# A change to a kernel

A Trainium2 kernel in raw Bass. Each change is traced through the code before it is run; then its result is given, and at the end why.

## The inputs

From the reference program:

~~~python
kernel_name = 'mk_decoder_preln_d1_seqx_r8_6795c0'
~~~

The reference program's inputs, by name, type and shape:

~~~text
x: float32 [128, 64, 128]
ctx_1024: float32 [128, 64, 128]
mask_BxS2_if1: int32 [128, 64]
L0_attn_Wq: float32 [128, 128]
L0_attn_Wk: float32 [128, 128]
L0_attn_Wv: float32 [128, 128]
L0_attn_Wo: float32 [128, 128]
L0_ffn_ln_scale: float32 [128]
L0_ffn_ln_bias: float32 [128]
L0_ffn_gate_w: float32 [8, 128]
L0_ffn_Wg: float32 [8, 128, 256]
L0_ffn_Wu: float32 [8, 128, 256]
L0_ffn_Wd: float32 [8, 256, 128]
L0_ffn_sWg: float32 [128, 256]
L0_ffn_sWu: float32 [128, 256]
L0_ffn_sWd: float32 [256, 128]
~~~

## The kernel

This version passes the check below. Parts that the changes do not touch are left out, as marked.

~~~python
import numpy as np
import concourse.bass as bass
from concourse import mybir
from contextlib import ExitStack
F32 = mybir.dt.float32
BF16 = mybir.dt.bfloat16
F32R = mybir.dt.float32r
I32 = mybir.dt.int32
ALU = mybir.AluOpType
ACT = mybir.ActivationFunctionType
AX = mybir.AxisListType.X
P = 128
# ... lines 13 to 17 left out
GT = 4
GROUPS = TILES // GT
GS = GT * P // T
GN = GT * P
# ... lines 22 to 26 left out
E, INTER, TOP = 8, 256, 2
CH = INTER // P
# ... lines 29 to 71 left out
def on(g):
    return not isinstance(g, int) or 0 <= g < GROUPS
def since(g, first):
    return not isinstance(g, int) or g >= first
def decoder_block(nc, x, ctx, mask, wq, wk, wv, wo, ln_scale, ln_bias, gate_w, wg, wu, wd, swg, swu, swd,
# ... lines 77 to 79 left out
    with ExitStack() as stack:
# ... lines 81 to 99 left out
        shared_down_w = sb("shared_down_w", [P, CH, D])
        ones_row = sb("ones_row", [1, P], BF16)
        before = sb("before", [P, P], BF16)
# ... lines 103 to 111 left out
        a_rs = sb("a_rs", [P, GT])
        a_nm = sb("a_nm", [P, GT])
        a_xn = sb("a_xn", [P, GT, D])
        a_xnT = sb("a_xnT", [P, GN])
# ... lines 116 to 118 left out
        qT = sb("qT", [P, 2, GN])
        KQ = sb("KQ", [P, 2, 2, GS, C, T])
# ... lines 121 to 127 left out
        a_yT = sb("a_yT", [P, GN])
# ... lines 129 to 135 left out
        maskB = sb("maskB", [P, GN], I32)
        ctxT = sb("ctxT", [P, 2, GN])
        bias_row = sb("bias_row", [1, 2, GN], BF16)
# ... lines 139 to 152 left out
        c_xfT = sb("c_xfT", [P, GN])
# ... lines 154 to 156 left out
        c_sel = sb("c_sel", [P, GT, E], BF16)
        c_m = sb("c_m", [P, GT])
        c_best = sb("c_best", [P, TOP, GT])
        c_pos = sb("c_pos", [P, GT, E])
        c_hit = sb("c_hit", [P, TOP, GT, E])
        c_at = sb("c_at", [P, GT, TOP])
        c_idx = sb("c_idx", [P, 2, GT, TOP], I32)
        c_place = sb("c_place", [P, GT, TOP])
        c_base = sb("c_base", [P, E])
        pad = sb("pad", [P, ROW])
        tick = sb("tick", [P, 2])
        t_cnt = sb("t_cnt", [1, E])
        t_int = sb("t_int", [1, E], I32)
        t_nt = sb("t_nt", [1, E])
        t_sq = sb("t_sq", [1, E, E])
        t_end = sb("t_end", [1, E])
        t_ge = Kblk[0:1, :, :, :].rearrange("p m r n -> p (m r n)")[:, 0:TILE_MAX * E].rearrange("p (n e) -> p n e", e=E)
        t_e = sb("t_e", [1, TILE_MAX])
        t_st = sb("t_st", [1, TILE_MAX])
        t_pad = sb("t_pad", [1, E], I32)
        t_expert = sb("t_expert", [1, TILE_MAX], I32)
        t_row = sb("t_row", [1, TILE_MAX], I32)
        wup = KQ[:, :, :, :, :, :].rearrange("p a m b c n -> p (a m b c n)").rearrange("p (e m i) -> p e m i", e=E, m=2)
        wdn = Qblk[:, :, :, :].rearrange("p m r n -> p (m r n)").rearrange("p (e c d) -> p e c d", e=E, c=CH)
        s_sg = phi[:, :].rearrange("p (c n) -> p c n", c=CH)
        s_h = Vblk[:, :, :, :, :, :].rearrange("p m b r c e -> p (m b r c e)")[:, 0:2 * CH * GN]\
            .rearrange("p (m c n) -> p m c n", m=2, c=CH)
        WUP_N = E * 2 * INTER
        wup_hi = in_room_of("xfT", "wup_hi", [P, E, 2, INTER], F32R)
        wup_lo = in_room_of("KQ", "wup_lo", [P, E, 2, INTER], F32R)
        f_x = sb("f_x", [P, UNROLL, ROW])
        f_xT_hi = in_room_of("phi", "f_xT_hi", [P, 3, P], F32R)
        f_xT_lo = in_room_of("Ex", "f_xT_lo", [P, 3, P], F32R)
        f_sg, f_h, f_hT = (room[:, n * 3 * INTER:(n + 1) * 3 * INTER].rearrange("p (m i) -> p m i", i=INTER)
                           for room, n in ((qk[:, :], 0), (rot[:, :], 0), (Am[:, :, :].rearrange("p m n -> p (m n)"), 0)))
        f_y = sb("f_y", [P, UNROLL, D])
        y_in = Cblk[:, :, :, :, :, :, :].rearrange("p m b r c q e -> p (m b r c q e)")
        y_in2 = Kblk[:, :, :, :].rearrange("p m r n -> p (m r n)")
        names = """w_in x_in0 x_in1 x_in2 con_in s_in ffw_in set_z set_ps set_cp set_ps2 set_d
            a_st a_ag a_ve a_pw a_rsd a_xnd a_xnT_ps a_xnTd a_qk_ps a_qkd a_v_ps a_vd a_r2 a_r1 a_rt a_mn a_ex a_ph
            a_qT_ps a_qTd a_kT_ps a_kcd a_qb a_s a_am a_av a_dn a_rc a_yd a_yT_ps a_yTd a_o a_x1
            b_st b_ag b_ve b_pw b_rsd b_xnd b_qT_ps b_qcd b_in b_cT_ps b_cTd b_bi b_kb b_cb b_s b_mx b_mh
            b_e b_eT_ps b_eTd b_av b_rc b_yd b_x2
            c_st c_ag c_ve c_pw c_rsd c_xf c_cp c_v1 c_v2 c_ve2 c_rsd2 c_xfT_ps c_xfTd c_lg_ps c_ch c_lg c_ex c_seld
            c_ps c_posd c_hitd c_atd c_read c_idxd c_tick c_sc0 c_sc1
            t_ch t_done t_spare t_padded
            s_up s_si s_hd s_dn s_ac
            f_in0 f_in1 f_in2 f_in3 f_in4 f_in5 f_in6 f_in7 f_in8 f_in9 f_in10 f_in11 f_in12 f_in13 f_in14 f_xT_ps f_xTd f_xTl w_hi w_lo f_up f_si f_hd f_hT_ps f_hTd f_dn f_yd f_tick f_out0 f_out1 f_out2 f_out3 f_out4 f_out5 f_out6 f_out7 f_out8 f_out9 f_out10 f_out11 f_out12 f_out13 f_out14
            y_ld0 y_ld1 y_ld2 y_ld3 y_ad y_sum y_st""".split()
        S = {n: stack.enter_context(nc.semaphore(n)) for n in names}
        c_sc = [S["c_sc0"], S["c_sc1"]]
        f_in = [S[f"f_in{u}"] for u in range(UNROLL)]
        f_out = [S[f"f_out{u}"] for u in range(UNROLL)]
        y_ld = [S[f"y_ld{u}"] for u in range(Y_RING)]
        block = stack.enter_context(nc.Block())
        tok = x.rearrange("(t s) k d -> (s k) t d", s=2)
        tok_out = out.rearrange("(t s) k d -> (s k) t d", s=2)
        ctx_v = ctx.rearrange("b k d -> k b d")
        ctx_p = ctx.rearrange("(t s) k d -> (s k) t d", s=2)
        mixed_v = mixed.rearrange("(o t p) d -> o p t d", o=TOP, p=P)
        def group(i):
            return bass.ds(i * GT, GT)
        def steps(eng, step):
            first, last = BEHIND + 2, GROUPS - BEHIND
            for s in range(-3, first):
                step(s, s % 2)
            with eng.Fori(first, last - 1, 2) as s:
                step(s, 0)
                step(s + 1, 1)
            for s in range(last, GROUPS + BEHIND + 1):
                step(s, s % 2)
        def slot_of(g, k):
# ... lines 229 to 234 stand in the diff
            for u in range(UNROLL):
                slot(0, u)
            with eng.Fori(1, TURNS) as t:
                for u in range(UNROLL):
                    slot(t, u)
            for u in range(LAG):
                slot(TURNS, u)
        def tile_of(t, u, back):
            t, u = (t, u - back) if u >= back else (t - 1, u - back + UNROLL)
            return None if isinstance(t, int) and not 0 <= t < TURNS else (t, u)
        def is_first(t, u):
            return isinstance(t, int) and t == 0 and u == 0
        @block.sync
        def _(sp):
            sp.dma_start(con[:, :], consts).then_inc(S["con_in"], 16)
            for n, w in enumerate((wq, wk, wv, wo)):
                sp.dma_start(a_xn[:, n, :], w).then_inc(S["w_in"], 16)
            sp.dma_start(X[:, 0:GT, :], tok[:, 0:GT, :]).then_inc(S["x_in0"], 16)
            sp.dma_start(b_xn[0:E, 0, :], gate_w).then_inc(S["w_in"], 16)
            sp.dma_start(lnp[:, 0:1], ln_scale.rearrange("(d a) -> d a", a=1)).then_inc(S["w_in"], 16)
            sp.dma_start(lnp[:, 1:2], ln_bias.rearrange("(d a) -> d a", a=1)).then_inc(S["w_in"], 16)
            sp.dma_start(X[:, GT:X_FIRST, :], tok[:, GT:X_FIRST, :]).then_inc(S["x_in1"], 16)
            def load_ctx(j):
                sp.dma_start(ctxP[:, :, :], ctx_p[:, group(j), :]).then_inc(S["b_in"], 16)
                for half in range(2):
                    sp.dma_start(ctxD[half * T:(half + 1) * T, :, :],
                                 ctx_v[:, bass.ds(j * GS, GS), :]).then_inc(S["b_in"], 16)
                sp.dma_start(maskB[:, :], mask[bass.ds(j * GS, GS), :].rearrange("b k -> (b k)")
                             .rearrange("(o n) -> o n", o=1).to_broadcast([P, GN])).then_inc(S["b_in"], 16)
            load_ctx(0)
            sp.dma_start(X[:, X_FIRST:TILES, :], tok[:, X_FIRST:TILES, :]).then_inc(S["x_in2"], 16)
            for n, w in enumerate((swg, swu)):
                sp.dma_start(shared_up_w[:, n, :], w).then_inc(S["s_in"], 16)
            sp.dma_start(shared_down_w[:, :, :], swd.rearrange("(c i) d -> i c d", c=CH)).then_inc(S["s_in"], 16)
            sp.wait_ge(S["set_z"], 2)
            sp.wait_ge(S["set_d"], 2)
            sp.dma_start(routed[E * REGION:E * REGION + SPARE * P, :].rearrange("(n p) f -> p n f", p=P),
                         pad[:, :].rearrange("p (o f) -> p o f", o=1).to_broadcast([P, SPARE, ROW]))\
                .then_inc(S["t_spare"], 16)
            with sp.Fori(1, GROUPS) as j:
                sp.wait_ge(S["con_in"], 16)
                sp.wait_ge(S["b_cT_ps"], j)
                sp.wait_ge(S["b_cb"], 4 * j)
                sp.wait_ge(S["b_bi"], j)
                sp.wait_ge(S["b_cTd"], j)
                load_ctx(j)
            sp.wait_ge(S["a_s"], GS * GROUPS)
            sp.wait_ge(S["b_s"], GS * GROUPS)
            for n, w in enumerate((wg, wu)):
                sp.dma_start(wup[:, :, n, :], w.rearrange("e d i -> d e i")).then_inc(S["ffw_in"], 16)
            for c in range(CH):
                sp.dma_start(wdn[:, :, c, :],
                             wd[:, c * P:(c + 1) * P, :].rearrange("e i d -> i e d")).then_inc(S["ffw_in"], 16)
            sp.wait_ge(S["t_done"], 1)
            for e in range(E):
                at = sp.value_load(t_pad[0:1, e:e + 1], min_val=e * REGION, max_val=e * REGION + TOKENS)
                sp.dma_start(routed[bass.ds(at, P), :], pad[:, :]).then_inc(S["t_padded"], 16)
            sp.wait_ge(S["t_padded"], 16 * E)
            sp.wait_ge(S["t_spare"], 16)
            for m in range(2):
                sp.wait_ge(c_sc[m], 16 * GT * TOP * (GROUPS // 2))
            def load_tile(t, u):
                at = sp.value_load(t_row[0:1, bass.ds(t * UNROLL + u, 1)], min_val=0,
                                   max_val=E * REGION + (SPARE - 1) * P)
                if since(t, 1):
                    sp.wait_ge(f_out[u], 16 * t)
                sp.dma_start(f_x[:, u, :], routed[bass.ds(at, P), :]).then_inc(f_in[u], 16)
            for u in range(UNROLL):
                load_tile(0, u)
            with sp.Fori(1, TURNS) as t:
                for u in range(UNROLL):
                    load_tile(t, u)
            for u in range(UNROLL):
                sp.wait_ge(f_out[u], 16 * TURNS)
            def load_mixed(i, u):
                sp.dma_start(y_in[:, u * GN:(u + 1) * GN].rearrange("p (t d) -> p t d", t=GT),
                             mixed_v[0][:, group(i), :]).then_inc(y_ld[u], 16)
                sp.dma_start(y_in2[:, u * GN:(u + 1) * GN].rearrange("p (t d) -> p t d", t=GT),
# ... lines 313 to 320 left out
        def _(pe):
# ... lines 322 to 493 left out
                          start=True, stop=False, skip_group_check=True)
                for t in range(GT - 1):
                    later = GT - 1 - t
                    pe.matmul(bank[:, (t + 1) * E:GT * E], ones[:, :],
                              c_sel[:, t:t + 1, :].to_broadcast([P, later, E]), start=False, stop=False,
                              skip_group_check=True)
                for t in range(GT):
                    ins = pe.matmul(bank[:, GT * E:(GT + 1) * E], ones[:, :], c_sel[:, t, :], start=False,
                                    stop=(t == GT - 1), skip_group_check=True)
                ins.then_inc(S["c_ps"], 1)
            def s_up(i):
                if i == 0:
                    pe.wait_ge(S["s_in"], 3 * 16)
                    pe.wait_ge(S["a_yd"], GT * GROUPS)
                    pe.wait_ge(S["b_eTd"], GS * GROUPS)
                for c in range(CH):
                    if i:
                        pe.wait_ge(S["s_hd"], CH * i + c - 1)
                    for m in range(2):
                        ins = pe.matmul(banks[S_UP[c][m]][:, :], shared_up_w[:, m, c * P:(c + 1) * P],
                                        xfT[:, i * GN:(i + 1) * GN], start=True, stop=True)
                    ins.then_inc(S["s_up"], 1)
            def s_down(i):
                pe.wait_ge(S["s_hd"], CH * i + CH)
                if i >= 2:
                    pe.wait_ge(S["s_ac"], i - 1)
                else:
                    pe.wait_ge(S["b_yd"], 8 * GROUPS)
                for t in range(GT):
                    for c in range(CH):
                        ins = pe.matmul(banks[S_O[i % 2]][:, t * D:(t + 1) * D], s_h[:, i % 2, c, t * P:(t + 1) * P],
                                        shared_down_w[:, c, :], start=(c == 0), stop=(c == CH - 1))
                ins.then_inc(S["s_dn"], 1)
            def step(s, par):
                f, a, h, b, c, d = s + 1, s, s - 1, s - 2, s - 3, s - BEHIND
                odd = 1 - par
                for k in range(GS):
                    if k == 0 and on(h):
                        b_ctx_T(h, a)
                    if k == 0 and on(f):
                        a_norm_T(f, d)
                    if k == 1 and on(f):
                        a_project(f, h)
                    if k == 2 and on(f):
                        a_project_v(f)
                    if k == 2 and on(h):
                        a_out_T(h, f, d)
                    if k == 3 and on(h):
                        a_out(h, f)
                    if k == 4 and on(c):
                        c_norm_T(c, h, odd)
                    if k == 5 and on(f):
                        a_q_T(f, h, c)
                    if k == 7 and on(h):
                        b_norm_T(h, f)
                    if on(b):
                        b_scores(b, k, par)
                    last_b, n = slot_of(b, k - 1)
                    if on(last_b):
                        b_probs_T(last_b, n)
                    next_a, m = slot_of(a, k + 1)
                    if on(next_a):
                        a_scores(next_a, m, odd if m == 0 else par)
                    if on(a):
                        a_values_wait(a, k)
                    if on(last_b):
                        b_values_wait(last_b, n)
                    for r in range(R):
                        if on(a):
                            ins_a = a_values(k, par, r)
                        if on(last_b):
                            ins_b = b_values(n, par if k else odd, r)
                    if on(a):
# ... lines 567 to 573 stand in the diff
                    if k == 6 and on(c):
                        c_logits(c, f, d)
                    i = shared_of(s, k)
                    if i in range(GROUPS):
                        s_up(i)
                    if i in range(1, GROUPS + 1):
                        s_down(i - 1)
            steps(pe, step)
            pe.wait_ge(S["s_ac"], GROUPS)
            pe.wait_ge(S["ffw_in"], (2 + CH) * 16)
            pe.wait_ge(S["w_lo"], E)
            pe.wait_ge(S["t_done"], 1)
            def tile_T(t, u):
                n = t * UNROLL + u
                pe.wait_ge(f_in[u], 16 * t + 16)
                if not is_first(t, u):
                    pe.wait_ge(S["f_xTl"], n)
                pe.transpose(banks[F_X][:, 0:P], f_x[:, u, 0:D], ident).then_inc(S["f_xT_ps"], 1)
            def load_expert(t, u):
                at = t_expert[0:1, bass.ds(t * UNROLL + u, 1)]
                pe.reg_load(experts[u % E_RING], at)
            def expert_of(tile):
                return pe.snap(experts[tile[1] % E_RING], min_val=0, max_val=E - 1)
            def tile_up(t, u, e):
                pe.wait_ge(S["f_xTl"], t * UNROLL + u + 1)
                for n, (x_part, w_part) in enumerate(((f_xT_hi, wup_hi), (f_xT_lo, wup_hi), (f_xT_hi, wup_lo))):
                    ins = pe.matmul(banks[F_UP[u % 3]][:, :], x_part[:, u % 3, :],
                                    w_part[:, bass.ds(e, 1), :, :].rearrange("p o m i -> p (o m i)"),
                                    start=(n == 0), stop=(n == 2))
                ins.then_inc(S["f_up"], 1)
            def hidden_T(t, u):
                pe.wait_ge(S["f_hd"], t * UNROLL + u + 1)
                for c in range(CH):
                    ins = pe.transpose(banks[F_HT[u % 3]][:, c * P:(c + 1) * P],
                                       f_h[:, u % 3, c * P:(c + 1) * P], ident)
                ins.then_inc(S["f_hT_ps"], 1)
            def tile_down(t, u, e):
                n = t * UNROLL + u
                pe.wait_ge(S["f_hTd"], n + 1)
                if not is_first(t, u):
                    pe.wait_ge(S["f_yd"], n)
                for c in range(CH):
                    ins = pe.matmul(banks[F_O][:, 0:D], f_hT[:, u % 3, c * P:(c + 1) * P],
                                    wdn[:, bass.ds(e, 1), c, :].rearrange("p o d -> p (o d)"),
                                    start=(c == 0), stop=(c == CH - 1))
                ins.then_inc(S["f_dn"], 1)
            def slot(t, u):
                last, third = tile_of(t, u, 1), tile_of(t, u, LAG)
                if tile_of(t, u, 0):
                    tile_T(t, u)
                if last:
                    tile_up(*last, expert_of(last))
                if tile_of(t, u, 0):
                    load_expert(t, u)
                if third:
                    tile_down(*third, expert_of(third))
                if tile_of(t, u, 2):
                    hidden_T(*tile_of(t, u, 2))
            experts = [pe.alloc_register(f"expert{n}") for n in range(E_RING)]
            routed_slots(pe, slot)
        @block.scalar
        def _(act):
            act.wait_ge(S["set_ps"], 1)
            act.copy(wqkvT[:, :], banks[0][:, 0:3 * D]).then_inc(S["set_cp"], 1)
            act.copy(woT[:, :], banks[0][:, 3 * D:4 * D]).then_inc(S["set_cp"], 1)
            act.wait_ge(S["set_ps2"], 1)
            act.copy(gate_sum[:, :], banks[1][:, E:2 * E]).then_inc(S["set_cp"], 1)
            def halves_of(bank, c):
                return banks[bank][c * T:(c + 1) * T, :].rearrange("p (b n) -> p b n", n=T)
            def normalise(i, src, rs, nm, dst, s_rs, s_xn):
                act.wait_ge(s_rs, i + 1)
                for t in range(GT):
# ... lines 646 to 651 left out
                normalise(f, x_tile(f), a_rs, a_nm, lambda t: a_xn[:, t, :], S["a_rsd"], S["a_xnd"])
# ... lines 653 to 655 left out
            def a_qk_evac(f):
                if since(f, 1):
                    act.wait_ge(S["a_ph"], f)
                for m, bank in enumerate((FRONT1, FRONT0)):
                    act.wait_ge(S["a_qk_ps"], 2 * f + m + 1)
                    act.copy(qk[:, m * GN:(m + 1) * GN], banks[bank][:, :]).then_inc(S["a_qkd"], 1)
# ... lines 662 to 719 left out
            def c_norm_evac(c, par):
# ... lines 721 to 724 left out
                act.copy(xfT[:, bass.ds(c * GN, GN)], banks[FRONT1][:, :]).then_inc(S["c_xfTd"], 1)
# ... lines 726 to 731 left out
            def s_silu(i):
                for c in range(CH):
                    act.wait_ge(S["s_up"], i * CH + c + 1)
                    if i:
                        act.wait_ge(S["s_hd"], (i - 1) * CH + c + 1)
# ... lines 737 to 798 left out
                act.dma_start(tok_out[:, group(i), :], X[:, group(i), :]).then_inc(S["y_st"], 16)
        @block.gpsimd
        def _(pool):
            pool.memset(rot[:, 0:P], 1.0).then_inc(S["set_z"], 1)
            pool.memset(pad[:, :], 0.0).then_inc(S["set_z"], 1)
            pool.memset(ones_row[:, :], 1.0).then_inc(S["set_z"], 1)
            pool.memset(ones[:, :], 1.0).then_inc(S["set_z"], 1)
            pool.memset(minus_half[:, :], -0.5).then_inc(S["set_z"], 1)
            pool.memset(epsilon[:, :], LN_EPS).then_inc(S["set_z"], 1)
            pool.memset(Vblk[:, :, :, :, :, :], 0.0).then_inc(S["set_z"], 1)
            pool.memset(Cblk[:, :, :, :, :, :, :], 0.0).then_inc(S["set_z"], 1)
            pool.wait_ge(S["set_z"], SET_ZERO - 1)
            pool.wait_ge(S["con_in"], 16)
            for m in range(2):
                for c in range(C):
                    mark = halves[:, c:c + 1].rearrange("p (a o) -> p a o", o=1)
                    pool.tensor_copy(Vblk[:, m, :, :, c, DH], mark.to_broadcast([P, GS, R]))
                    for q in range(2):
                        mark = halves[:, q:q + 1].rearrange("p (a o) -> p a o", o=1)
                        ins = pool.tensor_copy(Cblk[:, m, :, :, c, q, DH], mark.to_broadcast([P, GS, R // 2]))
            ins.then_inc(S["set_z"], 1)
            def carry_wait(u):
                return pool.tensor_tensor(tick[:, u:u + 1], minus_half[:, 0:1], minus_half[:, 0:1], ALU.add)
            rows = row.rearrange("p (r o) -> p r o", o=1).to_broadcast([P, R, T])
            def rsqrt(i, rs, nm, s_ve, s_pw, s_rs):
                pool.wait_ge(s_ve, 2 * i + 2)
                pool.tensor_tensor(rs[:, :], rs[:, :], minus_half[:, :], ALU.pow).then_inc(s_pw, 1)
                pool.wait_ge(s_pw, i + 1)
                pool.tensor_tensor(nm[:, :], nm[:, :], rs[:, :], ALU.mult).then_inc(s_rs, 1)
            def c_variance(c):
                pool.wait_ge(S["c_rsd"], c + 1)
                pool.tensor_tensor(c_rs2[:, :], c_mv[:, :, 1], c_rs[:, :], ALU.mult).then_inc(S["c_v1"], 1)
                pool.wait_ge(S["c_v1"], c + 1)
                pool.tensor_tensor(c_rs2[:, :], c_rs2[:, :], c_rs[:, :], ALU.mult).then_inc(S["c_v2"], 1)
                pool.wait_ge(S["c_v2"], c + 1)
                pool.tensor_tensor(c_rs2[:, :], c_rs2[:, :], epsilon[:, :], ALU.add).then_inc(S["c_ve2"], 1)
                pool.wait_ge(S["c_ve2"], c + 1)
                pool.tensor_tensor(c_rs2[:, :], c_rs2[:, :], minus_half[:, :], ALU.pow).then_inc(S["c_rsd2"], 1)
            def build(dst, src, k):
                return pool.tensor_tensor(dst[:, k % RING, :, :], src[:, k * T:(k + 1) * T].rearrange("p (o n) -> p o n", o=1)
                                          .to_broadcast([P, R, T]), rows, ALU.mult)
            def a_block(g, k, par):
                if k == 0:
                    pool.wait_ge(S["a_qTd"], g + 1)
                if since(g, 1) or k >= RING:
                    pool.wait_ge(S["a_s"], GS * g + k - RING + 1)
                build(Qblk, qT[:, par, :], k).then_inc(S["a_qb"], 1)
            def b_block(g, k, par):
                if k == 0:
                    pool.wait_ge(S["b_cTd"], g + 1)
                if since(g, 1) or k >= RING:
                    pool.wait_ge(S["b_s"], GS * g + k - RING + 1)
                build(Kblk, ctxT[:, par, :], k).then_inc(S["b_kb"], 1)
            def a_rope(f):
                pool.wait_ge(S["a_qkd"], 2 * f + 2)
                if since(f, 1):
                    pool.wait_ge(S["a_kT_ps"], f)
                src = qk[:, :].rearrange("p (n s f) -> p n s f", s=2, f=HALF)
                dst = phi[:, :].rearrange("p (n s f) -> p n s f", s=2, f=HALF)
                for half in range(2):
                    pool.tensor_tensor(dst[:, :, half, :], src[:, :, 1 - half, :],
                                       sin.rearrange("p (o f) -> p o f", o=1).to_broadcast([P, GT * 2 * H, HALF]),
                                       ALU.mult).then_inc(S["a_r2"], 1)
            def c_scatter(d, par, t):
                if t == 0:
                    pool.wait_ge(S["c_idxd"], d + 1)
                    pool.wait_ge(S["c_cp"], d + 1)
                    pool.wait_ge(S["c_ch"], C_STEPS * d + C_STEPS)
                    if since(d, 1):
                        pool.wait_ge(S["c_tick"], d)
                    carry_wait(1).then_inc(S["c_tick"], 1)
                for n in range(TOP):
# ... lines 871 to 876 stand in the diff
                for k in range(GS):
                    if k < 5 and on(a):
                        a_block(a, k + 3, par)
                    if k == 6 and on(f):
                        a_block(f, 0, odd)
                    if k == 6 and on(h):
                        rsqrt(h, b_rs, b_nm, S["b_ve"], S["b_pw"], S["b_rsd"])
                    for n in {6: (1,), 7: (2,)}.get(k, ()):
                        if on(f):
                            a_block(f, n, odd)
                    g, n = slot_of(b, k + 3)
                    if on(g):
                        b_block(g, n, odd if n < 3 else par)
                    if k == 2 and on(f):
                        a_rope(f)
                    if k == 2 and on(c):
                        rsqrt(c, c_rs, c_nm, S["c_ve"], S["c_pw"], S["c_rsd"])
                    if k == 4 and on(c):
# ... lines 895 to 912 stand in the diff
                    pool.wait_ge(S["f_tick"], t * UNROLL + u)
                carry_wait(0).then_inc(S["f_tick"], 1)
                pool.indirect_dma_start(mixed[:, :],
                                        bass.IndirectOffsetOnAxis(ap=f_x[:, u, D + 1:D + 2].bitcast(I32), axis=0),
                                        f_y[:, u, :], None, bounds_check=TOP * TOKENS - 1, oob_is_err=False)\
                    .then_inc(f_out[u], 16)
            def slot(t, u):
                tile = tile_of(t, u, LAG)
                if tile:
                    tile_scatter(*tile)
            routed_slots(pool, slot)
        @block.vector
        def _(dve):
            dve.memset(KQ[:, :, :, :, :, :], 0.0).then_inc(S["set_d"], 1)
            dve.wait_ge(S["set_z"], 2)
            dve.memset(pad[:, D + 1:D + 2].bitcast(I32), NOWHERE).then_inc(S["set_d"], 1)
            dve.wait_ge(S["con_in"], 16)
            dve.tensor_copy(before[:, :], const("before")).then_inc(S["set_d"], 1)
            dve.tensor_copy(c_base[:, :], const("region")).then_inc(S["set_d"], 1)
            dve.tensor_copy(c_place[:, :, :].rearrange("p t n -> p (t n)"), const("place")).then_inc(S["set_d"], 1)
            dve.wait_ge(S["w_in"], 7 * 16)
            dve.wait_ge(S["set_ps"], 1)
            dve.tensor_scalar(gateT[:, :], banks[1][:, 0:E], lnp[:, 0:1], None, ALU.mult).then_inc(S["set_d"], 1)
            dve.tensor_scalar(rot[:, P:P + E], banks[1][:, 0:E], lnp[:, 1:2], None, ALU.mult).then_inc(S["set_d"], 1)
            dve.wait_ge(S["set_cp"], 3)
            def statistics(i, src, stat, mv, rs, nm, s_st, s_ag, s_ve, s_xn):
                for t in range(GT):
                    dve.bn_stats(stat[:, t, :], src(t)).then_inc(s_st, 1)
                dve.wait_ge(s_st, GT * i + GT)
                if since(i, 1):
                    dve.wait_ge(s_xn, GT * i)
                dve.memset(rs[:, :], LN_EPS)
                for t in range(GT):
                    dve.bn_aggr(mv[:, t, :], stat[:, t, :]).then_inc(s_ag, 1)
                dve.wait_ge(s_ag, GT * i + GT)
                dve.tensor_tensor(rs[:, :], rs[:, :], mv[:, :, 1], ALU.add).then_inc(s_ve, 1)
                dve.tensor_scalar(nm[:, :], mv[:, :, 0], -1.0, None, ALU.mult).then_inc(s_ve, 1)
            def x_tile(i):
                return lambda t: X[:, bass.ds(i * GT + t, 1), :].rearrange("p o d -> p (o d)")
            def a_statistics(f):
                dve.wait_ge(S["x_in2" if since(f, X_FIRST // GT) else "x_in1" if f else "x_in0"], 16)
                statistics(f, x_tile(f), a_stat, a_mv, a_rs, a_nm, S["a_st"], S["a_ag"], S["a_ve"], S["a_xnd"])
            def a_rotate(f):
                dve.wait_ge(S["a_qkd"], 2 * f + 2)
                n = GT * 2 * H * 2
                dve.tensor_tensor(rot[:, :].rearrange("p (n f) -> p n f", f=HALF),
                                  qk[:, :].rearrange("p (n f) -> p n f", f=HALF),
                                  cos.rearrange("p (o f) -> p o f", o=1).to_broadcast([P, n, HALF]), ALU.mult)\
                    .then_inc(S["a_r1"], 1)
            def a_rotate2(f):
                dve.wait_ge(S["a_r1"], f + 1)
                dve.wait_ge(S["a_r2"], 2 * f + 2)
                for half, op in ((0, ALU.subtract), (1, ALU.add)):
                    v = rot[:, :].rearrange("p (n s f) -> p n s f", s=2, f=HALF)[:, :, half, :]
                    w = phi[:, :].rearrange("p (n s f) -> p n s f", s=2, f=HALF)[:, :, half, :]
                    dve.tensor_tensor(v, v, w, op).then_inc(S["a_rt"], 1)
            def a_feature(f):
                dve.wait_ge(S["a_ex"], f + 1)
                dve.scalar_tensor_tensor(phi[:, :], rot[:, :], 0.0, qk[:, :], ALU.max, ALU.add).then_inc(S["a_ph"], 1)
            def a_mask(a, k):
                dve.wait_ge(S["a_s"], GS * a + k + 1)
                dve.tensor_tensor(Am[:, k % 2, :].rearrange("p (r n) -> p r n", n=T),
                                  banks[A_S][:, :].rearrange("p (r n) -> p r n", n=T),
                                  causal.rearrange("p (o n) -> p o n", o=1).to_broadcast([P, R, T]), ALU.mult)\
                    .then_inc(S["a_am"], 1)
            def a_divide(g, m):
                dve.wait_ge(S["a_av"], GS * g + (m + 1) * (GS // 2))
                num = banks[A_O][:, 0:2 * H * E9].rearrange("p (t n e) -> p t n e", t=2, e=E9)
                dve.tensor_scalar(a_den[:, :, :], num[:, :, :, DH], DEN_EPS, None, ALU.max).then_inc(S["a_dn"], 1)
                dve.wait_ge(S["a_dn"], 2 * g + m + 1)
                dve.reciprocal(a_rec[:, :, :], a_den[:, :, :]).then_inc(S["a_rc"], 1)
                dve.wait_ge(S["a_rc"], 2 * g + m + 1)
# ... lines 985 to 999 left out
            def b_norm(h):
# ... lines 1001 to 1003 left out
                for t in range(GT):
                    dve.tensor_scalar(b_xn[:, t, :], x_tile(h)(t), b_mv[:, t, 0:1], b_rs[:, t:t + 1], ALU.subtract, ALU.mult)\
# ... lines 1006 to 1051 left out
            def c_softmax(c):
# ... lines 1053 to 1059 left out
                dve.tensor_tensor(c_p[:, :, :], c_p[:, :, :], per_token(c_m[:, :]), ALU.subtract).then_inc(S["c_lg"], 1)
# ... lines 1061 to 1079 left out
            def c_weights(d, par):
# ... lines 1081 to 1087 left out
                chain(dve.tensor_scalar(c_place[:, :, :], c_place[:, :, :], float(GN), None, ALU.add), C_STEPS)
# ... lines 1089 to 1092 left out
                                  per_expert(c_base[:, :]), ALU.add).then_inc(S["c_posd"], 1)
                dve.wait_ge(S["c_posd"], d + 1)
                dve.tensor_tensor(c_base[:, :], c_base[:, :], bank[:, GT * E:(GT + 1) * E], ALU.add).then_inc(S["c_read"], 1)
                dve.tensor_tensor(c_hit[:, :, :, :], c_pick[:, :, :, :],
                                  c_pos[:, :, :].rearrange("p (o t) e -> p o t e", o=1).to_broadcast([P, TOP, GT, E]),
                                  ALU.mult).then_inc(S["c_hitd"], 1)
                dve.wait_ge(S["c_hitd"], d + 1)
                dve.tensor_reduce(c_at[:, :, :].rearrange("p t n -> p n t"), c_hit[:, :, :, :], AX, ALU.add)\
                    .then_inc(S["c_atd"], 1)
                dve.wait_ge(S["c_atd"], d + 1)
                dve.tensor_copy(c_idx[:, par, :, :], c_at[:, :, :]).then_inc(S["c_idxd"], 1)
            links = [0]
            def link(ins):
                links[0] += 1
                ins.then_inc(S["t_ch"], 1)
                dve.wait_ge(S["t_ch"], links[0])
            nt = t_nt[:, :].rearrange("p (o e) -> p o e", o=1)
            def tiles_per_expert():
                dve.wait_ge(S["c_read"], GROUPS)
                dve.tensor_copy(t_pad[:, :], c_base[0:1, :])
                link(dve.tensor_tensor(t_cnt[:, :], c_base[0:1, :], const("region")[0:1, :], ALU.subtract))
                link(dve.tensor_scalar(t_int[:, :], t_cnt[:, :], float(P - 1), None, ALU.add))
                link(dve.tensor_scalar(t_int[:, :], t_int[:, :], TILE_BITS, None, ALU.arith_shift_right))
                link(dve.tensor_copy(t_nt[:, :], t_int[:, :]))
                link(dve.tensor_tensor(t_sq[:, :, :], const("upto")[0:1, :].rearrange("p (a b) -> p a b", b=E),
                                       nt.to_broadcast([1, E, E]), ALU.mult))
                link(dve.tensor_reduce(t_end[:, :], t_sq[:, :, :], AX, ALU.add))
            def tiles():
                tile_n = const("tile")[0:1, :]
                by_tile = [1, TILE_MAX, E]
                link(dve.tensor_tensor(t_ge[:, :, :], tile_n.rearrange("p (n o) -> p n o", o=1).to_broadcast(by_tile),
                                       t_end[:, :].rearrange("p (o e) -> p o e", o=1).to_broadcast(by_tile), ALU.is_ge))
                link(dve.tensor_reduce(t_e[:, :], t_ge[:, :, :], AX, ALU.add))
                link(dve.tensor_tensor(t_ge[:, :, :], t_ge[:, :, :], nt.to_broadcast(by_tile), ALU.mult))
                link(dve.tensor_reduce(t_st[:, :], t_ge[:, :, :], AX, ALU.add))
                link(dve.tensor_tensor(t_st[:, :], tile_n, t_st[:, :], ALU.subtract))
                link(dve.tensor_scalar(t_st[:, :], t_st[:, :], float(P), None, ALU.mult))
                link(dve.scalar_tensor_tensor(t_row[:, :], t_e[:, :], float(REGION), t_st[:, :], ALU.mult, ALU.add))
                dve.tensor_scalar(t_expert[:, :], t_e[:, :], float(E - 1), None, ALU.min).then_inc(S["t_done"], 1)
            def s_hidden(i):
                for c in range(CH):
                    dve.wait_ge(S["s_si"], i * CH + c + 1)
                    dve.tensor_tensor(s_h[:, i % 2, c, :], s_sg[:, c, :], banks[S_UP[c][1]][:, :], ALU.mult)\
                        .then_inc(S["s_hd"], 1)
            def s_add(i):
                dve.wait_ge(S["s_dn"], i + 1)
                xs = X[:, group(i), :]
                dve.tensor_tensor(xs, xs, banks[S_O[i % 2]][:, :].rearrange("p (t d) -> p t d", t=GT), ALU.add)\
                    .then_inc(S["s_ac"], 1)
            def step(s, par):
                e, f, a, h, b, c, d = s + 2, s + 1, s, s - 1, s - 2, s - 3, s - BEHIND
                odd = 1 - par
                for k in range(GS):
                    if k % 4 == 0:
                        g, m = (a, 0) if k else (a - 1, 1)
                        if on(g):
                            a_divide(g, m)
                    if k % 4 == 1:
                        g, m = (b, 0) if k == 5 else (b - 1, 1)
                        if on(g):
                            b_divide(g, m)
                    if on(a):
                        a_mask(a, k)
                    if k == 2 and on(f):
                        a_rotate(f)
                    if k == 4 and on(f):
                        a_feature(f)
                    if on(b):
                        b_max(b, k)
                    if k == 0 and on(h):
                        b_context(h, odd)
                    if k == 0 and on(d):
# ... lines 1165 to 1185 stand in the diff
                    if k == 6 and on(h):
                        b_norm(h)
                    if k == 7 and on(c):
                        c_softmax(c)
                    if k == 7 and on(s + 3):
                        a_statistics(s + 3)
                    i = shared_of(s, k)
                    if i in range(GROUPS):
                        s_hidden(i)
                    if i in range(1, GROUPS + 1):
                        s_add(i - 1)
            steps(dve, step)
            def tile_low(t, u):
                n = t * UNROLL + u
                dve.wait_ge(S["f_xTd"], n + 1)
                if since(t, 1) or u >= 3:
                    dve.wait_ge(S["f_up"], n - 2)
                dve.tensor_tensor(f_xT_lo[:, u % 3, :], banks[F_X][:, 0:P], f_xT_hi[:, u % 3, :], ALU.subtract)\
                    .then_inc(S["f_xTl"], 1)
            def hidden(t, u):
                dve.wait_ge(S["f_si"], t * UNROLL + u + 1)
                dve.tensor_tensor(f_h[:, u % 3, :], f_sg[:, u % 3, :], banks[F_UP[u % 3]][:, INTER:2 * INTER],
                                  ALU.mult).then_inc(S["f_hd"], 1)
            def hidden_evac(t, u):
                dve.wait_ge(S["f_hT_ps"], t * UNROLL + u + 1)
                dve.tensor_copy(f_hT[:, u % 3, :], banks[F_HT[u % 3]][:, 0:INTER]).then_inc(S["f_hTd"], 1)
            def slot(t, u):
                for stage, back in ((tile_low, 0), (hidden, 1), (hidden_evac, 2)):
                    tile = tile_of(t, u, back)
                    if tile:
                        stage(*tile)
            routed_slots(dve, slot)
            for i in range(GROUPS):
                u = i % Y_RING
                dve.wait_ge(y_ld[u], 32 * (i // Y_RING + 1))
                xs = X[:, group(i), :].rearrange("p t d -> p (t d)")
                dve.tensor_tensor(xs, xs, y_in[:, u * GN:(u + 1) * GN], ALU.add).then_inc(S["y_ad"], 1)
                dve.wait_ge(S["y_ad"], i + 1)
                dve.tensor_tensor(xs, xs, y_in2[:, u * GN:(u + 1) * GN], ALU.add).then_inc(S["y_sum"], 1)
_INS = ["x", "ctx_1024", "mask_BxS2_if1", "L0_attn_Wq", "L0_attn_Wk", "L0_attn_Wv", "L0_attn_Wo", "L0_ffn_ln_scale",
        "L0_ffn_ln_bias", "L0_ffn_gate_w", "L0_ffn_Wg", "L0_ffn_Wu", "L0_ffn_Wd", "L0_ffn_sWg", "L0_ffn_sWu",
        "L0_ffn_sWd"]
def kernel(**inputs):
    import numpy as _np
    import concourse.bacc as _bacc
    from concourse import mybir as _mybir
    from concourse.bass_utils import run_bass_kernel_spmd as _run
    nc = _bacc.Bacc("TRN2", target_bir_lowering=False, num_devices=1)
    arrays, args = {}, []
    for name in _INS:
        a = _np.ascontiguousarray(inputs[name])
        arrays[f"in_{name}"] = a
        args.append(nc.dram_tensor(f"in_{name}", a.shape, _mybir.dt.from_np(a.dtype), kind="ExternalInput").ap())
    a = shape_constants()
    arrays["shape_constants"] = a
    args.append(nc.dram_tensor("shape_constants", a.shape, _mybir.dt.from_np(a.dtype), kind="ExternalInput").ap())
    args.append(nc.dram_tensor("block_out", (SEQS, T, D), _mybir.dt.float32, kind="ExternalOutput").ap())
    decoder_block(nc, *args)
    r = _run(nc, [arrays], core_ids=[0])
    return r.results[0]["block_out"]
~~~

## The check

Each version is built for the chip and then run in the instruction-level simulator with its race detector on. The run must end, and the outputs must be finite and agree with the reference within bounds. A version can fail by a data race, a semaphore race, a deadlock, NaN or inf, wrong values, a read of memory that it has not written, or a refusal by the build. The simulator fills memory that was never written with NaN and refuses most reads of bytes that still belong to an earlier tile.

## Change 1, to the kernel above

~~~diff
--- before.py
+++ after.py
@@ -229,6 +229,8 @@
             return (g, k) if 0 <= k < GS else (g - 1, k + GS) if k < 0 else (g + 1, k - GS)
         def s_is_last(s):
             return isinstance(s, int) and s == GROUPS + BEHIND - 1
+        def routing(s):
+            return (0, 1, 1, 1, 2) if s_is_last(s) else (2, 3, 4, 4, 5)
         def shared_of(s, k):
             return (s - SHARED_FROM) * GS + k if isinstance(s, int) else -1
         def routed_slots(eng, slot):
@@ -567,7 +569,7 @@
                         ins_a.then_inc(S["a_av"], 1)
                     if on(last_b):
                         ins_b.then_inc(S["b_av"], 1)
-                    if k == 4 and on(d):
+                    if k == routing(s)[2] and on(d):
                         c_positions(d, h)
                     if k == 5 and on(f):
                         a_k_T(f, h, d)
@@ -871,6 +873,12 @@
                     pool.indirect_dma_start(routed[:, :], bass.IndirectOffsetOnAxis(ap=c_idx[:, par, t, n:n + 1], axis=0),
                                             c_row[:, par, t, n, :], None, bounds_check=E * REGION - 1, oob_is_err=False)\
                         .then_inc(c_sc[par], 16)
+            def split_weights(e):
+                pool.wait_ge(S["ffw_in"], (2 + CH) * 16)
+                pool.wait_ge(S["s_up"], CH * (WUP_N // GN))
+                pool.tensor_copy(wup_hi[:, e, :, :], wup[:, e]).then_inc(S["w_hi"], 1)
+                pool.wait_ge(S["w_hi"], e + 1)
+                pool.tensor_tensor(wup_lo[:, e, :, :], wup[:, e], wup_hi[:, e, :, :], ALU.subtract).then_inc(S["w_lo"], 1)
             def step(s, par):
                 e, f, a, h, b, c, d = s + 2, s + 1, s, s - 1, s - 2, s - 3, s - BEHIND
                 odd = 1 - par
@@ -895,18 +903,16 @@
                         c_variance(c)
                     if k == 3 and on(e):
                         rsqrt(e, a_rs, a_nm, S["a_ve"], S["a_pw"], S["a_rsd"])
-                    if k >= 6 and on(d):
-                        c_scatter(d, par, k - 6)
-                    if k < 2 and on(d - 1):
+                    if k < 2 and on(d - 1) and not s_is_last(s - 1):
                         c_scatter(d - 1, odd, k + 2)
+                    t = k - routing(s)[4] - (0 if s_is_last(s) else 1)
+                    if t >= 0 and on(d):
+                        if t < (GT if s_is_last(s) else 2):
+                            c_scatter(d, par, t)
+                    if s_is_last(s) and k < E // 2:
+                        for e in range(2 * k, 2 * k + 2):
+                            split_weights(e)
             steps(pool, step)
-            pool.wait_ge(S["ffw_in"], (2 + CH) * 16)
-            pool.wait_ge(S["s_up"], CH * -(-WUP_N // GN))
-            for e in range(E):
-                pool.tensor_copy(wup_hi[:, e, :, :], wup[:, e]).then_inc(S["w_hi"], 1)
-            for e in range(E):
-                pool.wait_ge(S["w_hi"], e + 1)
-                pool.tensor_tensor(wup_lo[:, e, :, :], wup[:, e], wup_hi[:, e, :, :], ALU.subtract).then_inc(S["w_lo"], 1)
             def tile_scatter(t, u):
                 pool.wait_ge(S["f_yd"], t * UNROLL + u + 1)
                 if not is_first(t, u):
@@ -1165,21 +1171,21 @@
                         c_probabilities(d)
                     if k == 1 and on(c):
                         c_statistics(c)
-                    if k == 2 and on(d):
+                    if k == routing(s)[0] and on(d):
                         c_first(d)
                     if k == 3 and on(h):
                         a_residual(h)
                     if k == 3 and on(f):
                         a_rotate2(f)
-                    if k == 3 and on(d):
+                    if k == routing(s)[1] and on(d):
                         c_second(d)
-                    if k == 4 and on(d):
+                    if k == routing(s)[3] and on(d):
                         c_weights(d, par)
-                    if k == 5 and on(d):
+                    if k == routing(s)[4] and on(d):
                         c_index(d, par)
-                    if k == 6 and s_is_last(s):
+                    if k == 3 and s_is_last(s):
                         tiles_per_expert()
-                    if k == 7 and s_is_last(s):
+                    if k == 4 and s_is_last(s):
                         tiles()
                     if k == 5 and on(h):
                         b_statistics(h)
~~~

### Trace

1. The hunks, in order.
- `routing(s)` returns five k indices: (0,1,1,1,2) for step `GROUPS + BEHIND - 1`, else (2,3,4,4,5).
- PE: `c_positions` moves from k == 4 to `routing(s)[2]`.
- Pool: new `split_weights(e)` touches `wup`, `wup_hi` (room of xfT), `wup_lo` (room of KQ), and `ffw_in`, `s_up`, `w_hi`, `w_lo`.
- Pool `step`: the scatter placement changes, and four k values of the last step run two `split_weights` each through `for e in range(2 * k, 2 * k + 2)`. The block after `steps(pool, step)` is removed.
- DVE: `c_first`, `c_second`, `c_weights`, `c_index`, `tiles_per_expert` and `tiles` take new k values in the last step.

2. `routing` on ordinary steps. `s_is_last` is False for a Fori expression, so the loop body gets (2,3,4,4,5), equal to the removed constants. The last step, s = GROUPS+BEHIND-1, lies in the unrolled tail `range(last, GROUPS + BEHIND + 1)`, where s is an int and d = GROUPS-1.

3. Scatter coverage. On an ordinary step t = k-5-1 = k-6, so k = 6, 7 give t = 0, 1; the next step gives t = 2, 3 at k = 0, 1. On the last step t = k-2, so k = 2..5 give t = 0..3, below GT = 4. The last step also runs group d-1's t = 2, 3 at k = 0, 1, because `s_is_last(s - 1)` is False there. One step later that guard is True and nothing repeats. Every group scatters four times, so `16 * GT * TOP * (GROUPS // 2)` is still met.

4. Do DVE and PE form a cycle in the last step? On DVE, k = 0 has `c_probabilities` then `c_first`; k = 1 has `c_second`, then `c_weights`; k = 2 has `c_index`. PE reaches `c_positions` at k = 1 after its k = 0 `s_up` and `s_down`. DVE's k = 0 `s_hidden` and `s_add` need only those and ACT's silu, so DVE can reach `c_second`. `c_positions` comes before PE's k = 1 `s_up`, which DVE needs only after `c_index` or later work. No cycle shows. The opening waits of `c_positions` and the ACT step are left out, so the bank condition rests on unseen lines.

5. `tiles_per_expert` at k = 3 waits `c_read >= GROUPS`, raised by `c_index` at k = 2, which is earlier on the queue. `tiles` at k = 4 follows it. `t_done` comes sooner, but the padding rows begin at the final `c_base` values, past the routed rows, and SP still waits for all of `c_sc` before loading tiles. This closes.

6. `split_weights` counts. WUP_N = 8*2*256 = 4096. KQ holds 2*2*GS*C*T elements and `wup` views all of it. GN = 512, and 4096 // 512 = 8 equals the old ceiling, so the wait is `s_up >= 16`. That covers the xfT columns 0 to 4095 that `wup_hi` overwrites. For each e, hi reads `wup[e]`, then `w_hi >= e + 1`, then lo overwrites the same slice. No other e reads that slice, so interleaving hi and lo is sound. e = 0..7 are covered by k = 0..3, and `w_lo` reaches E.

7. Can Pool's blocking on `s_up >= 16` starve PE? Groups a, b, c, f and h are off by the last step, so Pool owes only scatters. The visible `s_up`, `s_hidden` and `s_add` wait on no scatter, and group d's buffers of this parity depend on group d-2, whose scatters were issued earlier. The ffw loads need only `a_s` and `b_s`. No hang follows from the printed lines.

8. Names inside Pool `step`. The function opens with `e, f, a, h, b, c, d = s + 2, ...`, and `if k == 3 and on(e): rsqrt(e, a_rs, a_nm, S["a_ve"], S["a_pw"], S["a_rsd"])` uses that e on every trip. The new `for e in range(2 * k, 2 * k + 2)` is in the same function, not in `split_weights`, so it rebinds it. Does e then reach the k = 3 test with another value?
- At the start of the last step e = GROUPS+BEHIND+1, so `on(e)` would be False.
- k = 0 leaves e = 1, k = 1 leaves e = 3, k = 2 leaves e = 5.
- At k = 3 the rsqrt line stands before the new loop, so it sees e = 5.
- `on(5)` needs GROUPS > 5. A total of CH*GROUPS increments must meet `s_up >= 16`, so GROUPS is at least 8. The test is True.

So one extra `rsqrt(5, a_rs, a_nm, ...)` is issued.

9. What that extra call does. `pool.wait_ge(s_ve, 12)` is long met. `pool.tensor_tensor(rs, rs, minus_half, ALU.pow).then_inc(s_pw, 1)` writes `a_rs`. Then `pool.wait_ge(s_pw, i + 1)` waits for 6, but `a_pw` already stands at GROUPS, at least 8, from the real groups. It passes at once, whether or not the pow has completed. `pool.tensor_tensor(nm, nm, rs, ALU.mult)` then reads `a_rs`. In every legitimate call the count i + 1 is reached only by that call's own pow; here nothing orders the read behind the write.

10. Does Pool's queue order close it? The Trainium skill's GPSIMD page says completion gates only what waits on the instruction's semaphore and does not hold back the next Pool instruction. Each core does process its own 16 partitions, so the cross-core stale read it measured does not apply to this same-partition pair. The kernel nevertheless puts a semaphore between every dependent Pool pair: `c_variance` does so at each link, and even the `tick` rewrite is guarded by `c_tick`. A detector that requires completion order between same-engine accesses will see `a_rs` written and read with no effective wait.

11. Other consequences of the call. The values stay finite and feed nothing: `a_rs` and `a_nm` were last read by ACT's `normalise` for the final group. Pool's earlier `s_up >= 16` wait follows that through `a_yd`, so no cross-engine race on them arises. `a_rsd` ends one high, and its waits are `>=` at most GROUPS. Outputs are unaffected; the conflict is confined to `a_rs`.

12. Weighing. The routing moves, scatter counts and split order close on the printed lines. The rebound e is certain at build time and emits a pow and a mult with a stale wait between them on every schedule. The forecast is a data race on `a_rs` on Pool at k = 3 of the last step. The remaining chance of a pass is that the detector accepts in-order same-engine access.

Verdict before the run: it fails with a data race (chance of passing: 14 in 100).

### Result

The version failed with a data race.

~~~text
RaceCondition: Single-core race (core 0)
READ(a_rs) without proper synchronization with prior op WRITE(a_rs) which is Pool instruction #624, but this READ is only synchronized with Pool instructions through #622.
Prior Instruction I-10180 :  PL TensorTensor wait:S[a_ve]>=12 out=[dt.float32@a_rs_set:[[4, 128], [1, 4]]] in=[dt.float32@a_rs_set:[[4, 128], [1, 4]], dt.float32@minus_half_set:[[4, 128], [1, 4]]] op=AluOpType.pow  update:S[a_pw]++1
Current Instruction I-10182 :  PL TensorTensor wait:S[a_pw]>=6 out=[dt.float32@a_nm_set:[[4, 128], [1, 4]]] in=[dt.float32@a_nm_set:[[4, 128], [1, 4]], dt.float32@a_rs_set:[[4, 128], [1, 4]]] op=AluOpType.mult  update:S[a_rsd]++1
~~~

## Trying a fix

Steps 8 and 9 found this fault. The message's `a_ve` >= 12 and `a_pw` >= 6 are the counts of `rsqrt(5, ...)`, and #624 is its pow on `a_rs`. A repair must leave the step's `e` alone, so the loop over experts needs a name of its own.

~~~diff
--- before.py
+++ after.py
@@ -911,6 +911,6 @@
                             c_scatter(d, par, t)
                     if s_is_last(s) and k < E // 2:
-                        for e in range(2 * k, 2 * k + 2):
-                            split_weights(e)
+                        for expert in range(2 * k, 2 * k + 2):
+                            split_weights(expert)
             steps(pool, step)
             def tile_scatter(t, u):
~~~

With `e` left at `s + 2`, `on(e)` is False throughout the last step, and the stray pow and mult are never issued. The splits keep their arguments 0 to 7 and their counts. The remaining risk is a second fault behind the first: the split now sits between the last scatters, and the bank and buffer conditions of the earlier routing rest partly on left-out lines. The steps that checked counts and cycles hold, so a pass is likely. Chance of passing: 85 in 100.

The patched version passed the check.

The pass confirms that keeping the step's `e` at `s + 2` closes the reported race; the patched version was not run on a chip. It cures the fault, because the stray call is no longer issued, and adds no ordering. It gives up no overlap and no part of the change. The try's sentence that the steps on counts and cycles hold is too broad: one clause of step 4 is false, as the hindsight shows. No run tested the routing hunks alone.

## Why change 1 failed

The rule, from the message: a Pool read after a Pool write of the same bytes needs an explicit drain between them or a wait that cannot pass before that write has completed, such as one that counts the write's own increment; issue order does not count. Before the change `e` stayed `s + 2`, so every `rsqrt` call brought `s_pw` to the count it waited for by its own pow. On a chip (not run) the printed lines show no harm: `a_rs` and `a_nm` have no later use.

The trace in hindsight. Step 8 decided it by following the rebound `e` to the test at k = 3; step 9 gave the stale wait. One clause of step 4 is false: where `shared_of` gives a group at k = 1, DVE needs PE's k = 1 `s_up` in the `s_hidden` near the end of its own k = 1, which comes after `c_weights` but before `c_index` at k = 2. Its finding of no cycle stands, because the patched version keeps this order and passed. The result settles the doubt in steps 10 and 12: the detector does not accept Pool's issue order as ordering, even on the same partitions. Step 4 rested partly on left-out bodies and step 7 on the unprinted value of `BEHIND`; the patched version keeps the new routing and `split_weights`, and its pass settles both for the simulator. The trace named no second fault.

To carry over. When a loop moves into a Python function that already uses short group names, check that its variable does not rebind one tested later. A stray call with an old index meets its `>=` waits early, so its own write goes unordered.
